# A change to a kernel

A Trainium2 kernel in Tile for eight cores. Each change is traced through the code before it is run; then its result is given, and at the end why.

## The inputs

From the reference program:

~~~python
kernel_name = 'mk_adaln_d1_jaxref_r8_479349'
_drawn_inputs = setup_float32
def setup_float32(seed: int=0):
    np.random.seed(seed)
    _w = jnp.asarray
    def _L0_attn_setup():
        import jax, jax.numpy as jnp
        import numpy as np
        B, S, H = (4, 256, 256)
        key = jax.random.key(0)
        k1, k2, k3 = jax.random.split(key, 3)
        xav_qkv = float(np.sqrt(6.0 / (H + 3 * H)))
        xav_out = float(np.sqrt(6.0 / (H + H)))
        return {'hidden_states': jax.random.normal(k1, (B, S, H), dtype=jnp.float32), 'w_qkv': jax.random.uniform(k2, (3 * H, H), minval=-xav_qkv, maxval=xav_qkv, dtype=jnp.float32), 'b_qkv': jnp.zeros((3 * H,), dtype=jnp.float32), 'w_out': jax.random.uniform(k3, (H, H), minval=-xav_out, maxval=xav_out, dtype=jnp.float32), 'b_out': jnp.zeros((H,), dtype=jnp.float32)}
    _L0_attn_in = _L0_attn_setup()
    def _L0_ffn_setup():
        import jax, jax.numpy as jnp
        import numpy as np
        GROUP_SIZE = 64
        def ternary_quant(w_fp32, g=GROUP_SIZE):
            w = w_fp32.astype(jnp.bfloat16)
            w_g = w.reshape(-1, g)
            scale = jnp.clip(jnp.mean(jnp.abs(w_g), axis=-1, keepdims=True), 1e-08, None)
            q = jnp.clip(jnp.round(w_g / scale), -1, 1)
            w_hat = (q * scale).reshape(w.shape)
            return w + jax.lax.stop_gradient(w_hat - w)
        def rms_norm(x):
            eps = jnp.finfo(x.dtype).eps.astype(jnp.float32)
            xf = x.astype(jnp.float32)
            inv = jax.lax.rsqrt(jnp.mean(xf * xf, axis=-1, keepdims=True) + eps)
            return (xf * inv).astype(x.dtype)
        key = jax.random.key(0)
        k1, k2, k3 = jax.random.split(key, 3)
        B, S, D = (2, 256, 256)
        H = 4 * D
        x = jax.random.normal(k1, (B, S, D), dtype=jnp.float32).astype(jnp.bfloat16)
        w_gate_up = jax.random.normal(k2, (2 * H, D), dtype=jnp.float32) * 0.02
        w_proj = jax.random.normal(k3, (D, H), dtype=jnp.float32) * 0.02
        return {'x': x, 'w_gate_up': w_gate_up, 'w_proj': w_proj}
    _L0_ffn_in = _L0_ffn_setup()
    _L0_c = _w((lambda *s: np.random.randn(*s).astype(np.float32) * 0.05)(2, 256))
    _L0_wmod = _w((lambda *s: np.random.randn(*s).astype(np.float32) * 0.05)(256, 6 * 256) * 256 ** (-0.5))
    _d = {'L0_attn_hidden_states': _L0_attn_in['hidden_states'], 'L0_attn_w_qkv': _L0_attn_in['w_qkv'], 'L0_attn_b_qkv': _L0_attn_in['b_qkv'], 'L0_attn_w_out': _L0_attn_in['w_out'], 'L0_attn_b_out': _L0_attn_in['b_out'], 'L0_ffn_w_gate_up': _L0_ffn_in['w_gate_up'], 'L0_ffn_w_proj': _L0_ffn_in['w_proj'], 'L0_c': _L0_c, 'L0_wmod': _L0_wmod}
    _x0 = _d['L0_attn_hidden_states']
    _d['L0_attn_hidden_states'] = jax.random.normal(jax.random.fold_in(jax.random.key(0), 1), (2, 512, 256), dtype=_x0.dtype)
    del _x0
    return _d
def setup_float32(seed=0):
    import zlib
    import numpy as np
    out = dict(_drawn_inputs(seed))
    spreads = {'L0_attn_b_qkv': (0.0, 0.333), 'L0_attn_b_out': (0.0, 0.338)}
    factors = {}
    for name, (base, spread) in spreads.items():
        noise = np.random.default_rng([zlib.crc32(name.encode()), seed]).standard_normal(out[name].shape)
        drawn = base * np.exp(spread * noise) if base else spread * noise
        out[name] = jnp.asarray(drawn.astype(out[name].dtype))
    for name, factor in factors.items():
        out[name] = (out[name] * factor).astype(out[name].dtype)
    return out
def setup_inputs():
    return {k: jnp.asarray(v).astype(jnp.bfloat16) for k, v in setup_float32(0).items()}
~~~

## The kernel

This version passes the check below.

~~~python
from contextlib import ExitStack
import concourse.bass as bass
from concourse import mybir
from concourse.libnrt import PhysicalAddress, get_dma_mask_from_physical, logical_to_physical_core_id
from concourse.masks import make_identity
BF = mybir.dt.bfloat16
F32 = mybir.dt.float32
I16 = mybir.dt.int16
ALU = mybir.AluOpType
AF = mybir.ActivationFunctionType
X = mybir.AxisListType.X
E = mybir.EngineType
def input_shard_spec():
    return {
        "L0_attn_hidden_states": ("core_a", None, None),
        "L0_c": ("core_a", None),
        "L0_ffn_w_gate_up": (("core_a", "core_b", "hbm"), None),
        "L0_ffn_w_proj": (None, ("core_a", "core_b", "hbm")),
    }
def kernel(tc, ins, outs):
    nc = tc.nc
    x, c = ins["L0_attn_hidden_states"], ins["L0_c"]
    wqkv, bqkv = ins["L0_attn_w_qkv"], ins["L0_attn_b_qkv"]
    wout, bout = ins["L0_attn_w_out"], ins["L0_attn_b_out"]
    wgu, wpj, wmod = ins["L0_ffn_w_gate_up"], ins["L0_ffn_w_proj"], ins["L0_wmod"]
    out = outs[0]
    T, V_, S_, G_, Y_ = nc.tensor, nc.vector, nc.scalar, nc.gpsimd, nc.sync
    with (
        tc.sbuf_pool(name="sb", bufs=1) as sb,
        tc.psum_pool(name="ps", bufs=1) as pp,
        ExitStack() as gather,
    ):
        def bank(b, dt=F32):
            return pp.tile([128, 512 if dt == F32 else 1024], dt, name="b%d" % b, tag="b%d" % b)
        def t(shape, dt, name):
            return sb.tile(shape, dt, name=name)
        x_all = t([128, 4, 256], BF, "x_all")
        wn = t([128, 768], BF, "wn")
        cT = t([128, 2], BF, "cT")
        wm = [t([128, 2, w], BF, "wm%d" % i) for i, w in enumerate((512, 256, 768))]
        wq = t([128, 6, 256], BF, "wq")
        wo = t([128, 2, 256], BF, "wo")
        brow = t([8, 128], BF, "brow")
        bq = t([128, 8], BF, "bq")
        ident = t([128, 128], BF, "ident")
        ones = t([128, 128], BF, "ones")
        epst = t([128, 2], F32, "epst")
        bones = t([128, 128], BF, "bones")
        c0011 = t([128, 6], F32, "c0011")
        dmy = t([128, 512], BF, "dmy")
        dps = [bank(7)]
        def warm(n, w=512):
            for _ in range(n):
                T.matmul(dps[0][:, 0:w], lhsT=dmy[:, 0:128], rhs=dmy[:, 0:w], start=True, stop=True)
        yn = t([128, 3, 256], BF, "yn")
        yf = t([128, 4, 256], BF, "yf")
        wmr = wmod[:, :].rearrange("(k p) n -> p k n", p=128)
        wqr = wqkv[:, :].rearrange("(j p) d -> p j d", p=128)
        xr = x[0, :, :].rearrange("(t p) d -> p t d", p=128)
        with tc.manual_schedule(engines={E.PE, E.DVE, E.Activation, E.Pool, E.SP}):
            Y_.dma_start(out=x_all[:, 0:2, :], in_=xr[:, 0:2, :])
            S_.dma_start(out=x_all[:, 2:4, :], in_=xr[:, 2:4, :])
            Y_.dma_start(out=cT[:], in_=c[0, :].rearrange("(k p) -> p k", p=128))
            S_.dma_start(out=wq[:, 0:4, :], in_=wqr[:, 0:4, :])
            Y_.dma_start(out=wm[0][:], in_=wmr[:, :, 0:512])
            Y_.dma_start(out=wm[1][:], in_=wmr[:, :, 512:768])
            Y_.dma_start(out=wn[:, 0:512].rearrange("p (a d) -> p a d", a=2), in_=wgu[:, :].rearrange("(a p) d -> p a d", p=128))
            Y_.dma_start(out=wo[:], in_=wout[:, :].rearrange("(j p) d -> p j d", p=128))
            Y_.dma_start(out=wq[:, 4:6, :], in_=wqr[:, 4:6, :])
            Y_.dma_start(out=wn[:, 512:768].rearrange("p (a d) -> p a d", a=2), in_=wpj[:, :].rearrange("(a p) d -> p a d", p=128))
            Y_.dma_start(out=wm[2][:], in_=wmr[:, :, 768:1536])
            S_.preload_act_table_set("natural_log_exp_and_others")
            V_.memset(dmy[:], 0.0)
            V_.memset(ones[:], 1.0)
            V_.memset(bones[:], 0.0)
            V_.memset(bones[0:64, 0:64], 1.0)
            V_.memset(bones[64:128, 64:128], 1.0)
            V_.memset(yn[:], 0.0)
            V_.memset(c0011[:], 0.0)
            V_.memset(c0011[:, 2:4], 1.0)
            make_identity(nc, ident[:])
            G_.dma_start(out=brow[0:6, :], in_=bqkv[:].rearrange("(k p) -> k p", p=128))
            G_.dma_start(out=brow[6:8, :], in_=bout[:].rearrange("(k p) -> k p", p=128))
            G_.memset(epst[:, 0:1], 1e-5)
            G_.memset(epst[:, 1:2], 1.1920928955078125e-07)
            G_.memset(yf[:], 0.0)
            pid_pe = T.partition_id()
            warm(5)
            st = t([128, 4, 6], F32, "st")
            mv = t([128, 2, 2], F32, "mv")
            mv23 = [t([128, 2], F32, "mv%d" % i) for i in (2, 3)]
            rs = [t([128, w], F32, "rs%d" % i) for i, w in enumerate((2, 1, 1))]
            rl = t([128, 2], F32, "rl")
            rl23 = [t([128, 1], F32, "rl%d" % i) for i in (2, 3)]
            n1 = t([128, 4, 256], BF, "n1")
            ce = t([128, 2], F32, "ce")
            sc = t([128, 2], BF, "sc")
            V_.bn_stats(st[:, 0, :], x_all[:, 0, :])
            V_.bn_stats(st[:, 1, :], x_all[:, 1, :])
            V_.bn_aggr(mv[:, 0, :], st[:, 0, :])
            V_.bn_aggr(mv[:, 1, :], st[:, 1, :])
            S_.activation(ce[:], cT[:], AF.Exp, scale=-1.0)
            S_.activation(ce[:], ce[:], AF.Ln, bias=1.0)
            S_.activation(rl[:, 0:2], mv[:, 0:2, 1], AF.Ln, bias=epst[:, 0:1])
            S_.activation(ce[:], ce[:], AF.Exp, scale=-1.0)
            S_.activation(rs[0][:], rl[:, 0:2], AF.Exp, scale=-0.5)
            G_.tensor_tensor(sc[:], ce[:], cT[:], ALU.mult)
            V_.bn_stats(st[:, 2, :], x_all[:, 2, :])
            V_.bn_stats(st[:, 3, :], x_all[:, 3, :])
            V_.bn_aggr(mv23[0][:], st[:, 2, :])
            V_.bn_aggr(mv23[1][:], st[:, 3, :])
            for i in range(2):
                S_.activation(rl23[i][:], mv23[i][:, 1:2], AF.Ln, bias=epst[:, 0:1])
            for i in range(2):
                S_.activation(rs[1 + i][:], rl23[i][:], AF.Exp, scale=-0.5)
            upb = bank(1, BF)
            T.transpose(upb[:, 0:8], brow[:, :], ident[0:8, 0:8])
            ap_ = bank(0)
            for m in range(2):
                for k in range(2):
                    T.matmul(ap_[:, m * 256:(m + 1) * 256], lhsT=wq[:, k, m * 128:(m + 1) * 128], rhs=wq[:, 2 + k, :], start=k == 0, stop=k == 1)
            As = t([128, 2, 256], BF, "As")
            S_.copy(As[:], ap_[:].rearrange("p (m d) -> p m d", m=2))
            tp, tpo = bank(2, BF), [bank(3, BF), bank(6, BF)]
            for i in range(4):
                if i == 2:
                    V_.tensor_copy(bq[:], upb[:, 0:8])
                V_.tensor_scalar(n1[:, i, :], x_all[:, i, :], mv[:, i, 0:1] if i < 2 else mv23[i - 2][:, 0:1], rs[0][:, i:i + 1] if i < 2 else rs[i - 1][:], ALU.subtract, ALU.mult)
            def ntr(i):
                for k in range(2):
                    T.transpose(tp[:, k * 512 + i * 128:k * 512 + (i + 1) * 128], n1[:, i, k * 128:(k + 1) * 128], ident[:])
            md = [t([128, 4], F32, "md0"), t([128, 6], F32, "md1")]
            gs = [t([128, 2], F32, "gs%d" % b) for b in range(2)]
            gm = [t([128, 2], F32, "gm%d" % b) for b in range(2)]
            gg = [t([128, 2], F32, "gg0"), t([128, 2], BF, "gg1")]
            ugs = t([128, 2], F32, "ugs")
            c16 = t([128, 2], F32, "c16")
            sab = t([128, 2], BF, "sab")
            def mod(dst, w, n):
                for j in range(n):
                    for k in range(2):
                        T.matmul(dst[:, j:j + 1], lhsT=w[:, k, j * 128:(j + 1) * 128], rhs=sc[:, k:k + 1], start=k == 0, stop=k == 1)
            def sh(b, k):
                return md[b][:, k:k + 1]
            def scl(b, k):
                return md[b][:, 2 + k:3 + k]
            def gate(b, raw):
                G_.tensor_scalar(gs[b][:], raw, 0.0, 0.5, ALU.is_ge, ALU.subtract)
                G_.tensor_tensor(gm[b][:], raw, gs[b][:], ALU.mult)
                G_.tensor_scalar(gm[b][:], gm[b][:], 0.125, 4.0, ALU.max, ALU.mult)
                G_.tensor_tensor(gg[b][:], gs[b][:], gm[b][:], ALU.mult)
            ntr(0)
            ntr(1)
            mp0 = bank(4)
            mod(mp0, wm[0], 4)
            for k in range(2):
                T.transpose(tpo[k][:, 0:128], n1[:].rearrange("p t d -> p (t d)")[:, bass.ds((pid_pe % 4) * 256 + k * 128, 128)], ident[:])
            up_ = bank(1)
            for m in range(2):
                for k in range(2):
                    T.matmul(up_[:, m:m + 1], lhsT=wq[:, 2 + k, m * 128:(m + 1) * 128], rhs=bq[:, k:k + 1], start=k == 0, stop=k == 1)
            ug = bank(5)
            mod(ug, wm[1], 2)
            ntr(2)
            ntr(3)
            hq = [t([128, 128], BF, "hq%d" % k) for k in range(2)]
            V_.tensor_tensor(md[0][:], mp0[:, 0:4], c0011[:, 0:4], ALU.add)
            V_.tensor_scalar(hq[0][:], tpo[0][:, 0:128], scl(0, 0), sh(0, 0), ALU.mult, ALU.add)
            S_.activation(hq[1][:], tpo[1][:, 0:128], AF.Identity, scale=scl(0, 1), bias=sh(0, 1))
            G_.tensor_copy(sab[:], md[0][:, 0:2])
            V_.tensor_copy(gg[0][:], ug[:, 0:2])
            V_.tensor_scalar(c16[:], md[0][:, 2:4], 0.0625, None, ALU.mult)
            V_.tensor_scalar(gs[0][:], gg[0][:], 0.0, 2.0, ALU.is_ge, ALU.mult)
            V_.scalar_tensor_tensor(gm[0][:], gg[0][:], -1.0, gg[0][:], ALU.mult, ALU.max)
            V_.tensor_copy(ugs[:], up_[:, 0:2])
            V_.tensor_scalar(gm[0][:], gm[0][:], 0.25, None, ALU.max)
            nT = [t([128, 512], BF, "nT%d" % k) for k in range(2)]
            for k in range(2):
                S_.copy(nT[k][:], tp[:, k * 512:(k + 1) * 512])
            qp = [bank(0), bank(5)]
            for m in range(2):
                for k in range(2):
                    T.matmul(qp[m][:, 0:128], lhsT=As[:, k, m * 128:(m + 1) * 128], rhs=hq[k][:], start=k == 0, stop=k == 1)
            qT = [t([128, 128], BF, "qT%d" % m) for m in range(2)]
            V_.scalar_tensor_tensor(gg[0][:], gs[0][:], -1.0, gm[0][:], ALU.add, ALU.mult)
            V_.tensor_scalar(qT[0][:], qp[0][:, 0:128], ugs[:, 0:1], c16[:, 0:1], ALU.add, ALU.mult)
            V_.tensor_scalar(qT[1][:], qp[1][:, 0:128], ugs[:, 1:2], c16[:, 1:2], ALU.add, ALU.mult)
            dga = [t([128, 128], BF, "dga%d" % k) for k in range(2)]
            for k in range(2):
                V_.tensor_scalar(dga[k][:], ident[:], gg[0][:, k:k + 1], None, ALU.mult)
            absw = [t([128, w], BF, "absw%d" % i) for i, w in enumerate((512, 256))]
            sgn = [t([128, w], BF, "sgn%d" % i) for i, w in enumerate((512, 256))]
            sT = [t([128, w], BF, "sT%d" % i) for i, w in enumerate((512, 256))]
            cmp = [t([128, 256], BF, "cmp%d" % i) for i in range(3)]
            wsh = [t([128, 256], BF, "wsh%d" % i) for i in range(3)]
            sS = [t([128, 256], BF, "sS%d" % i) for i in range(3)]
            hv = [slice(0, 256), slice(256, 512)]
            tqg = bank(6, BF)
            for a in range(2):
                for k in range(2):
                    T.transpose(tqg[:, a * 256 + k * 128:a * 256 + (k + 1) * 128], wn[:, a * 256 + k * 128:a * 256 + (k + 1) * 128], ident[:])
            S_.activation(absw[0][:], tqg[:, 0:512], AF.Abs)
            S_.activation(sgn[0][:], tqg[:, 0:512], AF.Sign)
            sp_ = bank(3)
            for k in range(2):
                T.matmul(sp_[:], lhsT=qT[k][:], rhs=nT[k][:], start=k == 0, stop=k == 1)
            wtp = bank(1)
            for j in range(2):
                for k in range(2):
                    T.matmul(wtp[:, k * 256 + j * 128:k * 256 + (j + 1) * 128], lhsT=wo[:, j, k * 128:(k + 1) * 128], rhs=dga[j][:], start=True, stop=True)
            ssg = bank(2)
            T.matmul(ssg[:], lhsT=bones[:], rhs=absw[0][:], start=True, stop=True)
            nm = t([128, 1], F32, "nm")
            V_.tensor_reduce(nm[:], sp_[:], X, ALU.max, negate=True)
            V_.tensor_scalar(sT[0][:], ssg[:], 1.0 / 64, 1e-8, ALU.mult, ALU.max)
            for a in range(2):
                V_.scalar_tensor_tensor(cmp[a][:], sT[0][:, hv[a]], 0.5, absw[0][:, hv[a]], ALU.mult, ALU.is_lt)
            G_.tensor_tensor(sS[0][:], sT[0][:, hv[0]], sgn[0][:, hv[0]], ALU.mult)
            woT = t([128, 2, 256], BF, "woT")
            S_.copy(woT[:], wtp[:].rearrange("p (k o) -> p k o", k=2))
            tq2 = bank(5, BF)
            for a in range(2):
                T.transpose(tq2[:, a * 128:(a + 1) * 128], wn[:, 512 + a * 128:512 + (a + 1) * 128], ident[:])
            mp1 = bank(7)
            mod(mp1, wm[2], 6)
            bb = bank(6)
            T.matmul(bb[:, 0:256], lhsT=ident[:], rhs=x_all[:].rearrange("p t d -> p (t d)")[:, bass.ds((pid_pe % 4) * 256, 256)], start=True, stop=False)
            for k in range(2):
                T.matmul(bb[:, k * 128:(k + 1) * 128], lhsT=bq[:, 6 + k:7 + k].broadcast_to([128, 128]), rhs=dga[k][:], start=False, stop=False)
            bp_ = bank(0)
            def bmm(m):
                for k in range(2):
                    T.matmul(bp_[:, m * 256:(m + 1) * 256], lhsT=wq[:, 4 + k, m * 128:(m + 1) * 128], rhs=woT[:, k, :], start=k == 0, stop=k == 1)
            Bs = t([128, 2, 256], BF, "Bs")
            P = [t([128, 256], BF, "P%d" % h) for h in range(2)]
            PT = [t([128, 256], BF, "PT%d" % h) for h in range(2)]
            ptp = [bank(1, BF), bank(4, BF)]
            def ptr(h):
                for i in range(2):
                    T.transpose(ptp[h][:, i * 128:(i + 1) * 128], P[h][:, i * 128:(i + 1) * 128], ident[:])
            for h in range(2):
                S_.activation(P[h][:], sp_[:, h * 256:(h + 1) * 256], AF.Exp, bias=nm[:])
            bmm(0)
            ptr(0)
            bmm(1)
            ptr(1)
            S_.copy(PT[0][:], ptp[0][:, 0:256])
            V_.tensor_copy(PT[1][:], ptp[1][:, 0:256])
            S_.copy(Bs[:], bp_[:].rearrange("p (m d) -> p m d", m=2))
            S_.activation(absw[1][:], tq2[:, 0:256], AF.Abs)
            V_.tensor_tensor(wsh[0][:], cmp[0][:], sS[0][:], ALU.mult)
            wallg = [t([128, 8, 256], BF, "wallg%d" % a) for a in range(2)]
            wallp = t([128, 8, 256], BF, "wallp")
            cc = gather.enter_context(tc.collective(replica_groups=[list(range(8))], shared_outs=[wallg[0][:], wallg[1][:], wallp[:]], sems=3))
            def spread(i, dst):
                return cc.remote_dma_broadcast_einops(dst[:], wsh[i][:], remote_sem=cc.sems[i], repeat="R p f -> S p R f")
            incs = [spread(0, wallg[0])]
            V_.tensor_tensor(sS[1][:], sT[0][:, hv[1]], sgn[0][:, hv[1]], ALU.mult)
            V_.tensor_tensor(md[1][:], mp1[:, 0:6], c0011[:], ALU.add)
            ct = [bank(2), bank(3)]
            def ctm(h, c_):
                for i in (2 * h, 2 * h + 1):
                    T.matmul(ct[c_][:, 0:128], lhsT=n1[:, i, c_ * 128:(c_ + 1) * 128], rhs=PT[h][:, (i % 2) * 128:(i % 2 + 1) * 128], start=i == 0, stop=i == 3)
            for k in range(2):
                T.matmul(bb[:, 0:256], lhsT=bq[:, 4 + k:5 + k].broadcast_to([128, 128]), rhs=woT[:, k, :], start=False, stop=False)
            ctm(0, 0)
            ctm(0, 1)
            ctm(1, 0)
            ctm(1, 1)
            ss2 = bank(1)
            T.matmul(ss2[:, 0:256], lhsT=bones[:], rhs=absw[1][:], start=True, stop=True)
            for k in range(2):
                T.matmul(bb[:, 0:256], lhsT=sab[:, k:k + 1].broadcast_to([128, 128]), rhs=Bs[:, k, :], start=False, stop=k == 1)
            cT_ = [t([128, 128], BF, "cT_%d" % k) for k in range(2)]
            V_.tensor_scalar(cT_[0][:], ct[0][:, 0:128], scl(0, 0), None, ALU.mult)
            S_.activation(cT_[1][:], ct[1][:, 0:128], AF.Copy, scale=scl(0, 1))
            V_.tensor_tensor(wsh[1][:], cmp[1][:], sS[1][:], ALU.mult)
            incs.append(spread(1, wallg[1]))
            gate(1, md[1][:, 4:6])
            op_ = bank(0)
            for k in range(2):
                T.matmul(op_[:, 0:256], lhsT=cT_[k][:], rhs=Bs[:, k, :], start=k == 0, stop=k == 1)
            rp = bank(4)
            for i in range(4):
                T.matmul(rp[:, 0:1], lhsT=PT[i // 2][:, (i % 2) * 128:(i % 2 + 1) * 128], rhs=ones[:, 0:1], start=i == 0, stop=i == 3)
            xb = t([128, 256], F32, "xb")
            S_.copy(xb[:], bb[:, 0:256])
            S_.activation(sgn[1][:], tq2[:, 0:256], AF.Sign)
            rsum = t([128, 1], F32, "rsum")
            V_.tensor_scalar(sT[1][:], ss2[:, 0:256], 1.0 / 64, 1e-8, ALU.mult, ALU.max)
            G_.tensor_tensor(sS[2][:], sT[1][:], sgn[1][:], ALU.mult)
            V_.reciprocal(rsum[:], rp[:, 0:1])
            x2 = t([128, 256], F32, "x2")
            V_.scalar_tensor_tensor(x2[:], op_[:, 0:256], rsum[:], xb[:], ALU.mult, ALU.add)
            st2 = t([128, 6], F32, "st2")
            mv2 = t([128, 2], F32, "mv2")
            rs2 = t([128, 1], F32, "rs2")
            S_.preload_act_table_set("abs_reciprocal_sqrt_and_small")
            gbp = bank(3)
            for k in range(2):
                T.matmul(gbp[:, k * 128:(k + 1) * 128], lhsT=gg[1][:, k:k + 1].broadcast_to([128, 128]), rhs=ident[:], start=True, stop=True)
            GB = t([128, 256], F32, "GB")
            V_.bn_stats(st2[:], x2[:])
            V_.bn_aggr(mv2[:], st2[:])
            S_.activation(rs2[:], mv2[:, 1:2], AF.Abs_reciprocal_sqrt, bias=epst[:, 0:1])
            S_.copy(GB[:], gbp[:, 0:256])
            S_.preload_act_table_set("silu_and_others")
            n2 = [t([128, 128], BF, "n2%d" % k) for k in range(2)]
            V_.scalar_tensor_tensor(cmp[2][:], sT[1][:], 0.5, absw[1][:], ALU.mult, ALU.is_lt)
            for k in range(2):
                V_.tensor_scalar(n2[k][:], x2[:, k * 128:(k + 1) * 128], mv2[:, 0:1], rs2[:], ALU.subtract, ALU.mult)
            V_.tensor_tensor(wsh[2][:], cmp[2][:], sS[2][:], ALU.mult)
            incs.append(spread(2, wallp))
            dps[0] = bank(7)
            warm(4)
            t2 = [bank(2, BF), bank(4, BF)]
            for k in range(2):
                T.transpose(t2[k][:, 0:128], n2[k][:], ident[:])
            h2T = [t([128, 128], BF, "h2T%d" % k) for k in range(2)]
            for k in range(2):
                V_.tensor_scalar(h2T[k][:], t2[k][:, 0:128], scl(1, k), sh(1, k), ALU.mult, ALU.add)
            for i, w in enumerate((*wallg, wallp)):
                cc.wait_inc(cc.sems[i], incs[i], acquire=[w[:]])
            gather.close()
            hid = [t([128, 2, 128], BF, "hid%d" % q) for q in range(4)]
            sg = [t([128, 2, 128], F32, "sg%d" % q) for q in range(4)]
            def gu(base, q, b):
                pt = bank(b)
                for i in range(2):
                    for k in range(2):
                        T.matmul(pt[:, i * 128:(i + 1) * 128], lhsT=wallg[q // 2][:, base + 2 * (q % 2) + i, k * 128:(k + 1) * 128], rhs=h2T[k][:], start=k == 0, stop=k == 1)
                return pt
            def pv(z):
                return z[:, 0:256].rearrange("p (j t) -> p j t", j=2)
            hsq = [t([128, 2, 128], BF, "hsq%d" % q) for q in range(4)]
            def mul(q, up):
                V_.tensor_tensor(hid[q][:], sg[q][:], pv(up), ALU.mult)
            def silu(q, gp):
                S_.activation(sg[q][:], pv(gp), AF.Silu)
            g0, u0 = gu(0, 0, 0), gu(4, 0, 1)
            silu(0, g0)
            mul(0, u0)
            g1, u1 = gu(0, 1, 3), gu(4, 1, 5)
            silu(1, g1)
            mul(1, u1)
            for q in (0, 1):
                G_.tensor_tensor(hsq[q][:], hid[q][:], hid[q][:], ALU.mult)
            g2, g3 = gu(0, 2, 6), gu(0, 3, 7)
            silu(2, g2)
            silu(3, g3)
            u2, u3 = gu(4, 2, 0), gu(4, 3, 1)
            V_.tensor_tensor(hid[2][:], sg[2][:], pv(u2), ALU.mult)
            V_.tensor_tensor(hid[3][:], sg[3][:], pv(u3), ALU.mult)
            for q in (2, 3):
                V_.tensor_tensor(hsq[q][:], hid[q][:], hid[q][:], ALU.mult)
            S_.preload_act_table_set("abs_reciprocal_sqrt_and_small")
            yy, ssp = bank(4), bank(2)
            def sumsq(q):
                for j in range(2):
                    T.matmul(ssp[:, 0:1], lhsT=hsq[q][:, j, :], rhs=ones[:, 0:1], start=q + j == 0, stop=q + j == 4)
            def ymm(q):
                for j in range(2):
                    T.matmul(yy[:, 0:256], lhsT=hid[q][:, j, :], rhs=wallp[:, 2 * (2 * (q % 2) + j) + q // 2, :], start=q + j == 0, stop=q + j == 4)
            ymm(0)
            ymm(1)
            ymm(2)
            sumsq(0)
            sumsq(1)
            ymm(3)
            sumsq(2)
            sumsq(3)
            rr = t([128, 1], F32, "rr")
            S_.activation(rr[:], ssp[:, 0:1], AF.Abs_reciprocal_sqrt, bias=epst[:, 1:2], scale=1.0 / 1024)
            yt = t([128, 256], F32, "yt")
            V_.tensor_tensor(yt[:], yy[:, 0:256], GB[:], ALU.mult)
            yo = t([128, 256], BF, "yo")
            V_.scalar_tensor_tensor(yo[:], yt[:], rr[:], x2[:], ALU.mult, ALU.add)
        outr = out[:, :, :].rearrange("b (r p) d -> b p r d", p=128)
        nc.sync.dma_start(out=outr[0][:, 0, :], in_=yo[:])
        with tc.collective(replica_groups=[list(range(8))], shared_outs=[yn[:], yf[:]], sems=2) as cc:
            sn, sf = cc.sems
            for arm in tc.SwitchCoreId([E.Pool], n=256):
                rank = arm.logical % 8
                phys = [logical_to_physical_core_id(arm.logical - rank + r, arm.node_id_4, trn_type="TRN2") for r in range(8)]
                masks = [get_dma_mask_from_physical(p, phys[0]) for p in phys]
                to = PhysicalAddress.from_phys(phys[0], node_id=arm.node_id_4)
                to = dict(pid=to.pnc, routing_id=to.rid, dma_engine_mask=masks[rank])
                if 0 < rank < 4:
                    cc.remote_dma(yn[:, rank - 1, :], yo[:], remote_sem=sn, **to)
                elif rank >= 4:
                    cc.remote_dma(yf[:, rank - 4, :], yo[:], remote_sem=sf, **to)
                if rank == 0:
                    cc.wait_entry_barrier(synchronizes=[yn[:], yf[:]])
                    cc.wait_inc(sn, sum(bin(m).count("1") for m in masks[1:4]), acquire=[yn[:]])
                    cc.wait_inc(sf, sum(bin(m).count("1") for m in masks[4:8]), acquire=[yf[:]])
        nc.sync.dma_start(out=outr[0][:, 1:4, :], in_=yn[:])
        nc.sync.dma_start(out=outr[1], in_=yf[:])
~~~

## The check

Each version is built for the chip and then run in the instruction-level simulator with its race detector on. The run must end, and the outputs must be finite and agree with the reference within bounds. A version can fail by a data race, a semaphore race, a deadlock, NaN or inf, wrong values, a read of memory that it has not written, or a refusal by the build. The simulator fills memory that was never written with NaN and refuses most reads of bytes that still belong to an earlier tile. Tile gives a tile its slot at its first write; tiles of one tag take their slots in the order in which the code first writes them, while other ready work may be reordered; a deadlock over slots is found when the kernel is built.

## Change 1, to the kernel above

~~~diff
--- before.py
+++ after.py
@@ -114,7 +114,6 @@
             for i in range(2):
                 S_.activation(rs[1 + i][:], rl23[i][:], AF.Exp, scale=-0.5)
             upb = bank(1, BF)
-            T.transpose(upb[:, 0:8], brow[:, :], ident[0:8, 0:8])
             ap_ = bank(0)
             for m in range(2):
                 for k in range(2):
@@ -123,8 +122,6 @@
             S_.copy(As[:], ap_[:].rearrange("p (m d) -> p m d", m=2))
             tp, tpo = bank(2, BF), [bank(3, BF), bank(6, BF)]
             for i in range(4):
-                if i == 2:
-                    V_.tensor_copy(bq[:], upb[:, 0:8])
                 V_.tensor_scalar(n1[:, i, :], x_all[:, i, :], mv[:, i, 0:1] if i < 2 else mv23[i - 2][:, 0:1], rs[0][:, i:i + 1] if i < 2 else rs[i - 1][:], ALU.subtract, ALU.mult)
             def ntr(i):
                 for k in range(2):
@@ -149,20 +146,22 @@
                 G_.tensor_tensor(gm[b][:], raw, gs[b][:], ALU.mult)
                 G_.tensor_scalar(gm[b][:], gm[b][:], 0.125, 4.0, ALU.max, ALU.mult)
                 G_.tensor_tensor(gg[b][:], gs[b][:], gm[b][:], ALU.mult)
+            mp0 = bank(4)
+            T.transpose(upb[:, 0:8], brow[:, :], ident[0:8, 0:8])
+            mod(mp0, wm[0], 4)
+            V_.tensor_copy(bq[:], upb[:, 0:8])
             ntr(0)
             ntr(1)
-            mp0 = bank(4)
-            mod(mp0, wm[0], 4)
             for k in range(2):
                 T.transpose(tpo[k][:, 0:128], n1[:].rearrange("p t d -> p (t d)")[:, bass.ds((pid_pe % 4) * 256 + k * 128, 128)], ident[:])
+            ug = bank(5)
+            ntr(2)
+            ntr(3)
+            mod(ug, wm[1], 2)
             up_ = bank(1)
             for m in range(2):
                 for k in range(2):
                     T.matmul(up_[:, m:m + 1], lhsT=wq[:, 2 + k, m * 128:(m + 1) * 128], rhs=bq[:, k:k + 1], start=k == 0, stop=k == 1)
-            ug = bank(5)
-            mod(ug, wm[1], 2)
-            ntr(2)
-            ntr(3)
             hq = [t([128, 128], BF, "hq%d" % k) for k in range(2)]
             V_.tensor_tensor(md[0][:], mp0[:, 0:4], c0011[:, 0:4], ALU.add)
             V_.tensor_scalar(hq[0][:], tpo[0][:, 0:128], scl(0, 0), sh(0, 0), ALU.mult, ALU.add)
@@ -182,8 +181,8 @@
                 for k in range(2):
                     T.matmul(qp[m][:, 0:128], lhsT=As[:, k, m * 128:(m + 1) * 128], rhs=hq[k][:], start=k == 0, stop=k == 1)
             qT = [t([128, 128], BF, "qT%d" % m) for m in range(2)]
+            V_.tensor_scalar(qT[0][:], qp[0][:, 0:128], ugs[:, 0:1], c16[:, 0:1], ALU.add, ALU.mult)
             V_.scalar_tensor_tensor(gg[0][:], gs[0][:], -1.0, gm[0][:], ALU.add, ALU.mult)
-            V_.tensor_scalar(qT[0][:], qp[0][:, 0:128], ugs[:, 0:1], c16[:, 0:1], ALU.add, ALU.mult)
             V_.tensor_scalar(qT[1][:], qp[1][:, 0:128], ugs[:, 1:2], c16[:, 1:2], ALU.add, ALU.mult)
             dga = [t([128, 128], BF, "dga%d" % k) for k in range(2)]
             for k in range(2):
@@ -246,8 +245,8 @@
             ptr(1)
             S_.copy(PT[0][:], ptp[0][:, 0:256])
             V_.tensor_copy(PT[1][:], ptp[1][:, 0:256])
+            S_.activation(absw[1][:], tq2[:, 0:256], AF.Abs)
             S_.copy(Bs[:], bp_[:].rearrange("p (m d) -> p m d", m=2))
-            S_.activation(absw[1][:], tq2[:, 0:256], AF.Abs)
             V_.tensor_tensor(wsh[0][:], cmp[0][:], sS[0][:], ALU.mult)
             wallg = [t([128, 8, 256], BF, "wallg%d" % a) for a in range(2)]
             wallp = t([128, 8, 256], BF, "wallp")
@@ -269,27 +268,29 @@
             ctm(1, 1)
             ss2 = bank(1)
             T.matmul(ss2[:, 0:256], lhsT=bones[:], rhs=absw[1][:], start=True, stop=True)
+            rp = bank(4)
+            for i in range(4):
+                T.matmul(rp[:, 0:1], lhsT=PT[i // 2][:, (i % 2) * 128:(i % 2 + 1) * 128], rhs=ones[:, 0:1], start=i == 0, stop=i == 3)
             for k in range(2):
                 T.matmul(bb[:, 0:256], lhsT=sab[:, k:k + 1].broadcast_to([128, 128]), rhs=Bs[:, k, :], start=False, stop=k == 1)
             cT_ = [t([128, 128], BF, "cT_%d" % k) for k in range(2)]
             V_.tensor_scalar(cT_[0][:], ct[0][:, 0:128], scl(0, 0), None, ALU.mult)
             S_.activation(cT_[1][:], ct[1][:, 0:128], AF.Copy, scale=scl(0, 1))
+            rsum = t([128, 1], F32, "rsum")
+            S_.activation(sgn[1][:], tq2[:, 0:256], AF.Sign)
+            V_.reciprocal(rsum[:], rp[:, 0:1])
             V_.tensor_tensor(wsh[1][:], cmp[1][:], sS[1][:], ALU.mult)
             incs.append(spread(1, wallg[1]))
             gate(1, md[1][:, 4:6])
             op_ = bank(0)
             for k in range(2):
                 T.matmul(op_[:, 0:256], lhsT=cT_[k][:], rhs=Bs[:, k, :], start=k == 0, stop=k == 1)
-            rp = bank(4)
-            for i in range(4):
-                T.matmul(rp[:, 0:1], lhsT=PT[i // 2][:, (i % 2) * 128:(i % 2 + 1) * 128], rhs=ones[:, 0:1], start=i == 0, stop=i == 3)
+            dps[0] = bank(7)
+            warm(3)
             xb = t([128, 256], F32, "xb")
             S_.copy(xb[:], bb[:, 0:256])
-            S_.activation(sgn[1][:], tq2[:, 0:256], AF.Sign)
-            rsum = t([128, 1], F32, "rsum")
             V_.tensor_scalar(sT[1][:], ss2[:, 0:256], 1.0 / 64, 1e-8, ALU.mult, ALU.max)
             G_.tensor_tensor(sS[2][:], sT[1][:], sgn[1][:], ALU.mult)
-            V_.reciprocal(rsum[:], rp[:, 0:1])
             x2 = t([128, 256], F32, "x2")
             V_.scalar_tensor_tensor(x2[:], op_[:, 0:256], rsum[:], xb[:], ALU.mult, ALU.add)
             st2 = t([128, 6], F32, "st2")
@@ -311,8 +312,7 @@
                 V_.tensor_scalar(n2[k][:], x2[:, k * 128:(k + 1) * 128], mv2[:, 0:1], rs2[:], ALU.subtract, ALU.mult)
             V_.tensor_tensor(wsh[2][:], cmp[2][:], sS[2][:], ALU.mult)
             incs.append(spread(2, wallp))
-            dps[0] = bank(7)
-            warm(4)
+            warm(5)
             t2 = [bank(2, BF), bank(4, BF)]
             for k in range(2):
                 T.transpose(t2[k][:, 0:128], n2[k][:], ident[:])
~~~

### Trace

1. The hunks in the diff's order:
 - The `upb` transpose (tag b1) leaves its place before `ap_`.
 - The copy `bq <- upb` leaves the n1 loop.
 - `mp0 = bank(4)`, the `upb` transpose, `mod(mp0, ...)` and the `bq` copy now precede `ntr(0)`; `ntr(2)`, `ntr(3)` and `mod(ug)` (b5) now precede `up_` (b1).
 - `qT[0]` moves ahead of the last `gg[0]` op on DVE.
 - `absw[1]` (reads `tq2`, b5) moves ahead of the `Bs` copy on ScalarE.
 - The `rp` group (b4) moves ahead of the `sab` matmuls. Sign to `sgn[1]` and the reciprocal move up, and a new `dps` tile on b7 with `warm(3)` follows `op_`.
 - The later `dps[0] = bank(7)` goes and `warm(4)` becomes `warm(5)`.

2. Is `bq` written before it is read? PE order is `ap_`, `upb` transpose, `mod(mp0)`, `ntr(0)`, `ntr(1)`, `tpo`, `ntr(2)`, `ntr(3)`, `mod(ug)`, `up_`. The copy `V_.tensor_copy(bq[:], upb[:, 0:8])` is traced before the `up_` matmuls that read `bq[:, k:k+1]`. The later readers, `bq[:, 6 + k...]` and `bq[:, 4 + k...]`, come further on still. `brow` is filled by DMAs to rows 0:6 and 6:8, all eight rows, traced earlier, and `ident` comes from `make_identity` before that. Every byte has its writer first.

3. Does tag b1 still turn over? First writes run `upb`, `up_`, `wtp`, `ptp[0]`, `ss2`, `u0`, `u2`. `up_` needs `upb` released, which needs the `bq` copy. On DVE that copy stands after all four n1 ops and before `md[0]`. The n1 ops need the `rs` activations, which stand on ScalarE before `S_.copy(As...)` and do not wait on PE. The copy itself needs only the `upb` transpose, earlier on PE. No loop forms.

4. Can `mod(mp0)` ahead of `ntr(0)` block? It reads `sc`, made by `G_.tensor_tensor(sc[:], ce[:], cT[:], ...)` from ScalarE's `ce`, none of it dependent on PE. Its `wm[0]` load is queued at the top. `mp0` is the first tile of b4, so no slot wait exists.

5. `ug` on b5 is that tag's first tile; `qp[1]` follows and needs `V_.tensor_copy(gg[0][:], ug[:, 0:2])`. DVE reaches that after `md[0]` and `hq[0]`, which need `mp0` and `tpo[0]`, both earlier on PE than `qp`. `ugs` needs `up_`, also ahead of `qp`. The chain runs one way.

6. Does the DVE swap change a value? `qT[0]` reads `qp[0]`, `ugs`, `c16`; the moved op writes `gg[0]` from `gs[0]`, `gm[0]`. The sets are disjoint, and `dga` still reads `gg[0]` afterwards.

7. ScalarE swap: `absw[1]` needs only `tq2`, `Bs` needs `bp_`; PE issues both producers, through `bmm(1)`, without awaiting either result. `ss2` reads `absw[1]` and the `sab` matmuls read `Bs`, both later.

8. `rp` on b4 follows `ptp[1]`, whose reader is `V_.tensor_copy(PT[1]...)`. That precedes `ctm(1, 0)`, which already needs `PT[1]`. Does the early group disturb the open `bb` accumulation? `bb` is b6 and `rp` b4. The Trainium skill's PSUM page says a starting matmul clears written bits only in its own 2 KiB bank, so `bb` keeps its sums.

9. The reciprocal on DVE now stands before `wsh[1]`, waiting on PE's `rp`. PE reaches `rp` after `ctm` and `ss2`, needing `PT`, `n1`, `absw[1]`; nothing there needs `wsh[1]` or `rsum`. On ScalarE, Sign precedes `xb` and reads `tq2`, live until u1 takes b5. The exp-and-ln set is still loaded, as at Sign's old place, since the next preload follows `x2`. `sgn[1]` still precedes `sS[2]`.

10. b7: first `dps`, `mp1`, second `dps`, `g3`. `warm(3)` needs `mp1` released, hence `V_.tensor_tensor(md[1]...)`. On DVE that stands before `cT_[0]`, which `op_` already awaits, so PE is past it. `warm(5)` writes the same tile through `dps[0]`; no other engine reads it, and both bursts are PE writes in one queue with start=True. `g3` comes after them. `dmy` was zeroed at the start.

11. Do t2 and `yy` on b4 still find `rp` free? `rp`'s only reader is now earlier. `x2` reads `rsum`, `op_` and `xb`, all written above it. Semaphores, the order of `incs` and the gate on Pool are untouched.

12. No fault is found. The riskiest new access is the second b7 tile written by `warm(3)` over `mp1`, closed by the `md[1]` read preceding `cT_[0]`. The forecast is a pass.

Verdict before the run: it passes the check (chance of passing: 94 in 100).

### Result

The version passed the check.

## Why change 1 passed

A near version read memory that it had not written, or went out of bounds:

~~~text
concourse.bass_interp.WorkerFailure: Worker process crashed during simulation: 1 (exit code 1), 2 (exit code 1), 3 (exit code 1), 4 (exit code 1), 5 (exit code 1), 6 (exit code 1), 7 (exit code 1), 8 (exit code 1)
Worker 1 raised RuntimeError: Attempt to read data for psum tensor b1_188 (id: 2) accessed memory that's uninitialized
(The other workers' errors are in this exception's `raised`, and on stderr.)
~~~

From that version to this one:

~~~diff
--- before.py
+++ after.py
@@ -127,5 +127,4 @@
                 for k in range(2):
                     T.transpose(tp[:, k * 512 + i * 128:k * 512 + (i + 1) * 128], n1[:, i, k * 128:(k + 1) * 128], ident[:])
-            V_.tensor_copy(bq[:], upb[:, 0:8])
             md = [t([128, 4], F32, "md0"), t([128, 6], F32, "md1")]
             gs = [t([128, 2], F32, "gs%d" % b) for b in range(2)]
@@ -151,4 +150,5 @@
             T.transpose(upb[:, 0:8], brow[:, :], ident[0:8, 0:8])
             mod(mp0, wm[0], 4)
+            V_.tensor_copy(bq[:], upb[:, 0:8])
             ntr(0)
             ntr(1)
~~~

The order of `upb`'s write and read is where it could most easily have broken. The change moves `T.transpose(upb[:, 0:8], brow[:, :], ident[0:8, 0:8])` far down, and its only reader, `V_.tensor_copy(bq[:], upb[:, 0:8])`, had to follow it. In the passing version the transpose stands before `mod(mp0, wm[0], 4)` and the copy right after that call, so the copy is traced against a written tile and depends on the transpose. The copy also precedes the `up_` matmuls that read `bq[:, k:k+1]`.

The near version had the copy just after the definition of `ntr`, ahead of the transpose. No write to `upb` preceded it in the program, so no dependence could make it wait for one. The message, "Attempt to read data for psum tensor b1_188 ... uninitialized", names a tag b1 tile; it does not name the instruction, but this copy is the only line that differs from the version that passed, and `upb` is the tag b1 tile that it reads. The rule comes from the code and the message: a dependence runs from an earlier traced write to a later read, so a read traced first reads unwritten bytes.

The other moves keep each writer ahead of its reader, as with `rp` before `V_.reciprocal(rsum[:], rp[:, 0:1])`.

The trace in hindsight. The forecast was right. Step 2 decided it: it put the transpose, then the `bq` copy, then the `up_` readers in order. Its PE list recounts correctly against the code. In step 10 the b7 sequence of first `dps`, `mp1`, second `dps`, `g3` also holds. Step 3 is false in one name: its b1 list has the right count of seven first writes, but the last is `u3`, from `gu(4, 3, 1)`, while `u2`, from `gu(4, 2, 0)`, is on b0. The slip does not touch the forecast, since the change moves neither tile. The pass settles, for the simulator, the slot turnover doubts of steps 3, 5 and 10 and the accumulation doubt of step 8; the chip was not run.

To carry over. When a producer such as a PSUM transpose is moved down the program, check that every reader of that tile is moved below it as well, because a read traced before the first write has no dependence to hold it back.
